# Two gated Flamingo layers: gated attention, quantised FFN, time-warping alignment, MoE

A Trainium2 kernel in Tile, and a series of changes to it. Each change is traced through the code, then its result is given.

The kernel keeps `X`, `CT`, `CD` and all weights in the `keep` pool for its whole run, and each phase opens its own pools in an `ExitStack` and closes them at the end. The first layer runs gated attention over 32 batches and then an FFN on values rounded to integers; matrix products go to PSUM, and VectorE and ScalarE evacuate them. The second layer writes a distance matrix to `d_dram`, runs a time-warping recurrence over it in row chunks, walks the path backwards through `DV`, and adds the aligned context to `X`. A last phase finds a top-k threshold for the expert gates bit by bit, applies eight experts and stores `X` to `out`. Every ordering between engines and DMAs comes from dependencies recorded on the tiles; the code sets no semaphore itself.

## The inputs

The reference program's inputs, by name, type and shape:

~~~text
x: float32 [32, 128, 128]
ctx_1024: float32 [32, 128, 128]
g_xattn: float32 [2]
g_ffn: float32 [2]
L0_xattn_ifgate_w: float32 [16, 384]
L0_xattn_ifgate_b: float32 [16]
L0_xattn_outnorm_w: float32 [128]
L0_ffn_W1: float32 [512, 128]
L0_ffn_b1: float32 [512]
L0_ffn_W2: float32 [128, 512]
L0_ffn_b2: float32 [128]
L1_ffn_gate_weight: float32 [8, 128]
L1_ffn_w1: float32 [8, 512, 128]
L1_ffn_b1: float32 [8, 512]
L1_ffn_w2: float32 [8, 128, 512]
L1_ffn_b2: float32 [8, 128]
~~~

## The kernel

This version passes the check below.

~~~python
from contextlib import ExitStack
import concourse.bass as bass
import concourse.tile as tile
from concourse import mybir
from concourse.masks import make_identity
from concourse._compat import with_exitstack
F32 = mybir.dt.float32
BF16 = mybir.dt.bfloat16
I32 = mybir.dt.int32
U8 = mybir.dt.uint8
AF = mybir.ActivationFunctionType
ALU = mybir.AluOpType
AX = mybir.AxisListType
PSUM = bass.MemoryType.PSUM
DRAM = bass.MemoryType.DRAM
P = 128
B = 32
S = 128
D = 128
NH = 8
DH = 16
HID = 512
NC = HID // P
E = 8
KTH = 4 * 128 * 6
GB = 4
NG = B // GB
HW = 32
MAGIC = 12582912.0
BIG = 1e30
CHUNKS = tuple((16 * k, 16) for k in range(7)) + ((112, 8), (120, 8))
@with_exitstack
def tile_flamingo_gated(
    ctx: ExitStack,
    tc: tile.TileContext,
    x: bass.AP,
    ctx_t: bass.AP,
    ctx_d: bass.AP,
    g_xattn: bass.AP,
    g_ffn: bass.AP,
    ifg_w: bass.AP,
    ifg_b: bass.AP,
    outnorm_w: bass.AP,
    w1: bass.AP,
    b1: bass.AP,
    w2: bass.AP,
    b2: bass.AP,
    gate_w: bass.AP,
    mw1: bass.AP,
    mb1: bass.AP,
    mw2: bass.AP,
    mb2: bass.AP,
    out: bass.AP,
):
    nc = tc.nc
    def pool(stack, name, bufs=1, space=None):
        kw = {} if space is None else {"space": space}
        return stack.enter_context(tc.tile_pool(name=name, bufs=bufs, **kw))
    def new(p, shape, dt, tag, bufs=None):
        kw = {} if bufs is None else {"bufs": bufs}
        return p.tile(shape, dt, tag=tag, name=tag, **kw)
    keep = pool(ctx, "keep")
    dram = pool(ctx, "dram", space=DRAM)
    X = new(keep, [P, B, D], F32, "X")
    CT = new(keep, [P, B, D], F32, "CT")
    CD = new(keep, [P, B, S], F32, "CD")
    wg = new(keep, [P, 3, 2 * NH], F32, "wg")
    gb = new(keep, [P, 2 * NH], F32, "gb")
    onw = new(keep, [P, D], F32, "onw")
    gx = new(keep, [P, 2], F32, "gx")
    gf = new(keep, [P, 2], F32, "gf")
    w1s = new(keep, [P, HID], F32, "w1s")
    w2s = new(keep, [P, NC, D], F32, "w2s")
    b1s = new(keep, [P, NC], F32, "b1s")
    b2s = new(keep, [P, D], F32, "b2s")
    gws = new(keep, [P, E], F32, "gws")
    mw1s = new(keep, [P, E, HID], F32, "mw1s")
    mw2s = new(keep, [P, E, NC, D], F32, "mw2s")
    mb1s = new(keep, [P, E, NC], F32, "mb1s")
    mb2s = new(keep, [E, D], F32, "mb2s")
    for q in range(4):
        nc.sync.dma_start(out=X[:, 8 * q : 8 * q + 8, :], in_=x[:, 8 * q : 8 * q + 8, :])
        nc.scalar.dma_start(out=CD[:, 8 * q : 8 * q + 8, :], in_=ctx_d[:, 8 * q : 8 * q + 8, :])
    nc.gpsimd.dma_start(out=wg, in_=ifg_w)
    nc.gpsimd.dma_start(out=gb, in_=ifg_b.to_broadcast([P, 2 * NH]))
    nc.gpsimd.dma_start(out=gx, in_=g_xattn.to_broadcast([P, 2]))
    nc.gpsimd.dma_start(out=gf, in_=g_ffn.to_broadcast([P, 2]))
    nc.gpsimd.dma_start(out=onw, in_=outnorm_w.to_broadcast([P, D]))
    nc.gpsimd.dma_start(out=b2s, in_=b2.to_broadcast([P, D]))
    for q in range(4):
        nc.sync.dma_start(out=CT[:, 8 * q : 8 * q + 8, :], in_=ctx_t[:, 8 * q : 8 * q + 8, :])
    nc.sync.dma_start(out=w1s, in_=w1)
    nc.sync.dma_start(out=w2s, in_=w2)
    nc.sync.dma_start(out=b1s, in_=b1)
    nc.sync.dma_start(out=gws, in_=gate_w)
    nc.sync.dma_start(out=mb1s, in_=mb1)
    nc.sync.dma_start(out=mb2s, in_=mb2)
    nc.sync.dma_start(out=mw1s, in_=mw1)
    nc.sync.dma_start(out=mw2s, in_=mw2)
    ident = new(keep, [P, P], F32, "ident")
    make_identity(nc, ident)
    identb = new(keep, [P, P], BF16, "identb")
    nc.vector.tensor_copy(identb, ident)
    ones = new(keep, [P, P], F32, "ones")
    nc.gpsimd.memset(ones, 1.0)
    onesb = new(keep, [P, P], BF16, "onesb")
    nc.gpsimd.memset(onesb, 1.0)
    one_c = new(keep, [P, 1], F32, "one_c")
    nc.gpsimd.memset(one_c, 1.0)
    magic_c = new(keep, [P, 1], F32, "magic_c")
    nc.gpsimd.memset(magic_c, MAGIC)
    tgx = new(keep, [P, 2], F32, "tgx")
    nc.scalar.activation(tgx, gx, AF.Tanh)
    tgf = new(keep, [P, 2], F32, "tgf")
    nc.scalar.activation(tgf, gf, AF.Tanh)
    def inv_sqrt(p, v, n, tag):
        s = new(p, [P, n], F32, tag + "_s", bufs=2)
        nc.scalar.activation(s, v, AF.Sqrt)
        r = new(p, [P, n], F32, tag + "_r", bufs=2)
        nc.vector.reciprocal(r, s)
        nc.vector.tensor_mul(r, v, r)
        nc.vector.tensor_add(r, r, s)
        nc.vector.tensor_scalar(r, r, 0.5, None, ALU.mult)
        nc.vector.reciprocal(r, r)
        return r
    def layernorm_transposed(take):
        with ExitStack() as st:
            lp = pool(st, "ln", bufs=2)
            lps = pool(st, "lnps", bufs=2, space=PSUM)
            for q in range(4):
                xq = X[:, 8 * q : 8 * q + 8, :]
                part = new(lp, [P, 8, 8], F32, "part")
                nm = new(lp, [P, 8], F32, "nm")
                def row_sums(v):
                    nc.vector.tensor_reduce(
                        part, v.rearrange("p b (k e) -> p b k e", e=D // 8), AX.X, ALU.add
                    )
                    nc.vector.tensor_reduce(nm, part, AX.X, ALU.add)
                row_sums(xq)
                nc.vector.tensor_scalar(nm, nm, -1.0 / D, None, ALU.mult)
                xc = new(lp, [P, 8, D], F32, "xc")
                nc.vector.tensor_tensor(
                    xc, xq, nm.unsqueeze(2).to_broadcast([P, 8, D]), ALU.add
                )
                xsq = new(lp, [P, 8, D], F32, "xsq")
                nc.scalar.activation(xsq, xc, AF.Square)
                row_sums(xsq)
                ve = new(lp, [P, 8], F32, "ve")
                nc.vector.tensor_scalar(ve, nm, 1.0 / D, 1e-5, ALU.mult, ALU.add)
                r = inv_sqrt(lp, ve, 8, "lnr")
                for h in range(2):
                    tp = new(lps, [P, GB, S], F32, "tp")
                    for i in range(GB):
                        j = GB * h + i
                        y = new(lp, [P, D], F32, "y", bufs=4)
                        nc.vector.tensor_scalar(y, xc[:, j, :], r[:, j : j + 1], None, ALU.mult)
                        nc.tensor.transpose(tp[:, i, :], y, ident)
                    take(2 * q + h, tp)
    def max_everywhere(p, psp, stat, n, tag):
        row = new(psp, [n, P], F32, tag + "_row", bufs=1)
        nc.tensor.transpose(row, stat, ident)
        red = new(p, [n, 1], F32, tag + "_red")
        nc.vector.tensor_reduce(red, row, AX.X, ALU.max)
        dg = new(p, [n, n], F32, tag + "_dg")
        nc.vector.tensor_scalar(dg, ident[:n, :n], red, None, ALU.mult)
        bc = new(psp, [P, n], F32, tag + "_bc", bufs=1)
        nc.tensor.matmul(bc, lhsT=ones[:n, :], rhs=dg, start=True, stop=True)
        got = new(p, [P, n], F32, tag)
        nc.vector.tensor_copy(got, bc)
        return got
    def affine_scale(p, mm, tag):
        sc = new(p, [P, 1], F32, tag + "_sc")
        nc.vector.tensor_tensor(sc, mm[:, 0:1], mm[:, 1:2], ALU.add)
        nc.vector.tensor_scalar(sc, sc, 1.0 / 255.0, 1e-8, ALU.mult, ALU.max)
        inv = new(p, [P, 1], F32, tag + "_inv")
        nc.vector.reciprocal(inv, sc)
        zp = new(p, [P, 1], F32, tag + "_zp")
        nc.vector.tensor_scalar(zp, mm[:, 1:2], inv, 300.0, ALU.mult, ALU.min)
        nc.vector.tensor_scalar(zp, zp, -300.0, MAGIC, ALU.max, ALU.add)
        nc.vector.tensor_scalar(zp, zp, MAGIC, -128.0, ALU.subtract, ALU.add)
        nc.vector.tensor_scalar(zp, zp, -128.0, 127.0, ALU.max, ALU.min)
        lo = new(p, [P, 1], F32, tag + "_lo")
        nc.vector.tensor_scalar(lo, zp, -1.0, MAGIC - 128.0, ALU.mult, ALU.add)
        hi = new(p, [P, 1], F32, tag + "_hi")
        nc.vector.tensor_scalar(hi, zp, -1.0, MAGIC + 127.0, ALU.mult, ALU.add)
        return sc, inv, lo, hi
    w1q = new(keep, [P, HID], BF16, "w1q")
    w2q = new(keep, [P, NC, D], BF16, "w2q")
    wsc = new(keep, [P, 2], F32, "wsc")
    with ExitStack() as st:
        wp = pool(st, "wq")
        wps = pool(st, "wqps", space=PSUM)
        w2f = w2s.rearrange("p c d -> p (c d)")
        w2qf = w2q.rearrange("p c d -> p (c d)")
        wst = new(wp, [P, 2], F32, "wst")
        nc.vector.tensor_reduce(wst[:, 0:1], w1s, AX.X, ALU.max, apply_absolute_value=True)
        nc.vector.tensor_reduce(wst[:, 1:2], w2f, AX.X, ALU.max, apply_absolute_value=True)
        wmx = max_everywhere(wp, wps, wst, 2, "wmx")
        nc.vector.tensor_scalar(wsc, wmx, 1.0 / 127.0, 1e-8, ALU.mult, ALU.max)
        winv = new(wp, [P, 2], F32, "winv")
        nc.vector.reciprocal(winv, wsc)
        for k, (src, dst) in enumerate(((w1s, w1q), (w2f, w2qf))):
            t = new(wp, [P, HID], F32, "wtmp")
            nc.vector.tensor_scalar(t, src, winv[:, k : k + 1], 127.0, ALU.mult, ALU.min)
            nc.vector.tensor_scalar(t, t, -127.0, MAGIC, ALU.max, ALU.add)
            nc.vector.tensor_scalar(dst, t, MAGIC, None, ALU.subtract)
    with ExitStack() as st:
        ap = pool(st, "attn")
        YT = new(ap, [P, B, S], F32, "YT")
        layernorm_transposed(
            lambda g, tp: nc.scalar.copy(YT[:, GB * g : GB * g + GB, :], tp)
        )
        wkv = new(ap, [P, 2 * NH], F32, "wkv")
        nc.vector.tensor_add(wkv, wg[:, 1, :], wg[:, 2, :])
        gain = new(ap, [P, D], F32, "gain")
        nc.vector.tensor_scalar(gain, onw, 1.0, tgx[:, 0:1], ALU.add, ALU.mult)
        vas = []
        for k in range(2):
            va = new(ap, [P, 8 * NH, HW], F32, f"va{k}")
            nc.gpsimd.memset(va, 0.0)
            nc.gpsimd.memset(va[:, :, DH : DH + 1], 1.0)
            vas.append(va)
        mcol = new(ap, [P, NH], F32, "mcol")
        nc.gpsimd.memset(mcol, 1.0)
        nc.gpsimd.affine_select(
            out=mcol, in_=mcol, compare_op=ALU.is_ge, fill=0.0, base=0,
            pattern=[[-DH, NH]], channel_multiplier=1,
        )
        nc.gpsimd.affine_select(
            out=mcol, in_=mcol, compare_op=ALU.is_ge, fill=0.0, base=DH - 1,
            pattern=[[DH, NH]], channel_multiplier=-1,
        )
        tri = new(ap, [P, P], F32, "tri")
        nc.gpsimd.memset(tri, 1.0)
        nc.gpsimd.affine_select(
            out=tri, in_=tri, compare_op=ALU.is_ge, fill=0.0, base=0,
            pattern=[[1, P]], channel_multiplier=-1,
        )
        mneg = new(ap, [P, 4, P], BF16, "mneg")
        nc.gpsimd.memset(mneg, 0.0)
        nc.gpsimd.affine_select(
            out=mneg, in_=mneg, compare_op=ALU.is_ge, fill=-BIG, base=0,
            pattern=[[0, 4], [1, P]], channel_multiplier=-1,
        )
        ind = new(ap, [40, NH, P], F32, "ind")
        nc.gpsimd.memset(ind[32:40], 1.0)
        nc.gpsimd.affine_select(
            out=ind[32:40], in_=ind[32:40], compare_op=ALU.is_equal, fill=0.0, base=0,
            pattern=[[-1, NH], [0, P]], channel_multiplier=1,
        )
        rbs = []
        for k in range(2):
            rb = new(ap, [P, NH, P], F32, f"rb{k}")
            nc.gpsimd.memset(rb, 0.0)
            nc.gpsimd.memset(rb[0:8], 1.0)
            nc.gpsimd.affine_select(
                out=rb[0:8], in_=rb[0:8], compare_op=ALU.is_equal, fill=0.0, base=0,
                pattern=[[-1, NH], [0, P]], channel_multiplier=1,
            )
            rbs.append(rb)
        LT = new(ap, [P, B, S], F32, "LT")
        nc.gpsimd.memset(LT, 0.0)
        nc.gpsimd.memset(LT[32:40], -1.0)
        EM = new(ap, [P, B, NH], F32, "EM")
        g_dram = new(dram, [B, NH, S], F32, "g_dram")
        m_dram = new(dram, [B, NH, S], F32, "m_dram")
        with ExitStack() as st2:
            gp = pool(st2, "gates")
            gps = pool(st2, "gatesps", space=PSUM)
            pre = new(gps, [P, B, 2 * NH], F32, "pre")
            for b in range(B):
                nc.tensor.matmul(pre[:, b, :], lhsT=YT[:, b, :], rhs=wg[:, 0, :], start=True, stop=False)
                nc.tensor.matmul(pre[:, b, :], lhsT=CD[:, b, :], rhs=wkv, start=False, stop=True)
            th = new(gp, [P, B, 2 * NH], F32, "th")
            nc.vector.tensor_tensor(
                th, pre, gb.unsqueeze(1).to_broadcast([P, B, 2 * NH]), ALU.add
            )
            nc.scalar.activation(th, th, AF.Tanh, scale=1.0 / 15.0)
            sp = new(gp, [P, B, NH], F32, "sp")
            nc.scalar.activation(sp, th[:, :, NH : 2 * NH], AF.Exp, scale=-15.0)
            nc.scalar.activation(sp, sp, AF.Ln, bias=one_c)
            cs = new(gps, [P, B, NH], F32, "cs")
            nc.tensor.matmul(
                cs.rearrange("p b h -> p (b h)"), lhsT=tri,
                rhs=sp.rearrange("p b h -> p (b h)"), start=True, stop=True,
            )
            g = new(gp, [P, B, NH], F32, "g")
            nc.vector.scalar_tensor_tensor(g, th[:, :, 0:NH], 15.0, cs, ALU.mult, ALU.add)
            css = new(gp, [P, B * NH], F32, "css")
            nc.vector.tensor_copy(css, cs.rearrange("p b h -> p (b h)"))
            gf2 = g.rearrange("p b h -> p (b h)")
            gt_ps = new(gps, [P, 2, P], F32, "gt_ps")
            gt = new(gp, [P, 2, S], F32, "gt")
            mx = new(gp, [P, 2, S], F32, "mx")
            for k in range(2):
                nc.tensor.transpose(gt_ps[:, k, :], gf2[:, k * P : (k + 1) * P], ident)
            nc.vector.tensor_copy(gt, gt_ps)
            for k in range(2):
                nc.vector.tensor_tensor_scan(
                    mx[:, k, :], gt[:, k, :], gt[:, k, :], -3e38, ALU.max, ALU.max
                )
            nc.sync.dma_start(
                out=g_dram.rearrange("(k b) h t -> (b h) k t", k=2), in_=gt
            )
            nc.sync.dma_start(
                out=m_dram.rearrange("(k b) h t -> (b h) k t", k=2), in_=mx
            )
            mt_ps = new(gps, [P, 2, P], F32, "mt_ps")
            for k in range(2):
                nc.tensor.transpose(mt_ps[:, k, :], mx[:, k, :], ident)
            em = EM.rearrange("p b h -> p (b h)")
            nc.vector.tensor_sub(em, css, mt_ps.rearrange("p k t -> p (k t)"))
            nc.scalar.activation(em, em, AF.Exp)
            nc.sync.dma_start(out=LT[0:8], in_=g_dram.rearrange("b h t -> h b t"))
        ms = new(ap, [P, B, NH], F32, "ms")
        with ExitStack() as st2:
            hp = pool(st2, "heads", bufs=2)
            p_bi = pool(st2, "p_bi", bufs=2, space=PSUM)
            p_sc = pool(st2, "p_sc", bufs=2, space=PSUM)
            p_at = pool(st2, "p_at", bufs=2, space=PSUM)
            p_av = pool(st2, "p_av", bufs=2, space=PSUM)
            for b in range(B):
                if b % 8 == 0:
                    mr = new(hp, [40, 8, S], F32, "mr")
                    nc.sync.dma_start(
                        out=mr[32:40],
                        in_=m_dram[b : b + 8].rearrange("b h t -> h b t"),
                    )
                    va = vas[b // 8 % 2]
                    nc.gpsimd.tensor_copy(
                        va[:, :, 0:DH],
                        CT[:, b : b + 8, :].rearrange("p b (h e) -> p (b h) e", e=DH),
                    )
                rb = rbs[b % 2]
                nc.gpsimd.tensor_tensor(
                    rb[32:40],
                    mr[32:40, b % 8, :].unsqueeze(1).to_broadcast([8, NH, S]),
                    ind[32:40],
                    ALU.mult,
                )
                qm = new(hp, [P, NH, S], F32, "qm")
                for h in range(NH):
                    nc.vector.tensor_scalar(qm[:, h, :], YT[:, b, :], mcol[:, h : h + 1], None, ALU.mult)
                if b % 2 == 0:
                    av = new(p_av, [P, 2 * NH, HW], F32, "av")
                for hf in range(2):
                    heads = slice(4 * hf, 4 * hf + 4)
                    bi = new(p_bi, [P, 4, S], F32, "bi")
                    nc.tensor.matmul(
                        bi, lhsT=LT[:, b, :], rhs=rb[:, heads, :], start=True, stop=False
                    )
                    nc.tensor.matmul(bi, lhsT=identb, rhs=mneg, start=False, stop=True)
                    dm = new(hp, [P, 4, S], F32, "dm", bufs=3)
                    nc.scalar.activation(dm, bi, AF.Exp)
                    sc = new(p_sc, [P, 4, S], F32, "sc")
                    nc.tensor.matmul(sc, lhsT=CD[:, b, :], rhs=qm[:, heads, :], start=True, stop=True)
                    sm = new(hp, [P, 4, S], F32, "sm", bufs=3)
                    nc.vector.scalar_tensor_tensor(sm, sc, 0.25, dm, ALU.mult, ALU.mult)
                    at = new(p_at, [P, S], F32, "at")
                    for j in range(4):
                        nc.tensor.matmul(
                            at[HW * j : HW * (j + 1), :],
                            lhsT=va[:, b % 8 * NH + 4 * hf + j, :],
                            rhs=sm[:, j, :],
                            start=True,
                            stop=True,
                        )
                    ats = new(hp, [P, S], F32, "ats")
                    nc.scalar.copy(ats, at)
                    h0 = b % 2 * NH + 4 * hf
                    nc.tensor.transpose(
                        av[:, h0 : h0 + 4, :].rearrange("p h e -> p (h e)"), ats, ident
                    )
                if b % 2 == 1:
                    pair = slice(b - 1, b + 1)
                    den = new(hp, [P, 2 * NH], F32, "den")
                    nc.vector.scalar_tensor_tensor(
                        den, av[:, :, DH], -1.0, EM[:, pair, :].rearrange("p b h -> p (b h)"),
                        ALU.mult, ALU.max,
                    )
                    nc.vector.tensor_tensor(den, av[:, :, DH], den, ALU.max)
                    nc.vector.tensor_scalar(den, den, 5e-5, None, ALU.add)
                    nc.vector.reciprocal(den, den)
                    nc.vector.tensor_tensor(
                        YT[:, pair, :].rearrange("p b (h e) -> p (b h) e", e=DH),
                        av[:, :, 0:DH],
                        den.unsqueeze(2).to_broadcast([P, 2 * NH, DH]),
                        ALU.mult,
                    )
                if b % 8 == 7:
                    grp = slice(b - 7, b + 1)
                    sq = new(hp, [P, 8 * NH, DH], F32, "sq", bufs=1)
                    nc.gpsimd.tensor_mul(
                        sq.rearrange("p a e -> p (a e)"),
                        YT[:, grp, :].rearrange("p b d -> p (b d)"),
                        YT[:, grp, :].rearrange("p b d -> p (b d)"),
                    )
                    nc.vector.tensor_reduce(
                        ms[:, grp, :].rearrange("p b h -> p (b h)"), sq, AX.X, ALU.add
                    )
            msf = ms.rearrange("p b h -> p (b h)")
            nc.vector.tensor_scalar(msf, msf, 1.0 / DH, 1e-6, ALU.mult, ALU.add)
            rr = inv_sqrt(hp, msf, B * NH, "rms").rearrange("p (b h) -> p b h", h=NH)
            for q in range(4):
                grp = slice(8 * q, 8 * q + 8)
                hv = YT[:, grp, :].rearrange("p b (h e) -> p (b h) e", e=DH)
                nc.vector.tensor_tensor(
                    hv,
                    hv,
                    rr[:, grp, :].rearrange("p b h -> p (b h)").unsqueeze(2).to_broadcast([P, 8 * NH, DH]),
                    ALU.mult,
                )
                nc.gpsimd.tensor_mul(
                    YT[:, grp, :], YT[:, grp, :], gain.unsqueeze(1).to_broadcast([P, 8, D])
                )
                nc.vector.tensor_add(X[:, grp, :], X[:, grp, :], YT[:, grp, :])
    with ExitStack() as st:
        fp = pool(st, "ffn")
        fps = pool(st, "ffnps", space=PSUM)
        XQ = new(fp, [P, B * S], BF16, "XQ")
        HT = new(fp, [P, NC, B * S], F32, "HT")
        YT = new(fp, [P, B, S], F32, "YTf")
        xst = new(fp, [P, 2, NG], F32, "xst")
        def take(g, tp):
            nc.scalar.copy(YT[:, GB * g : GB * g + GB, :], tp)
            v = YT[:, GB * g : GB * g + GB, :].rearrange("p b s -> p (b s)")
            nc.vector.tensor_reduce(xst[:, 0, g : g + 1], v, AX.X, ALU.max)
            nc.vector.tensor_reduce(xst[:, 1, g : g + 1], v, AX.X, ALU.min, negate=True)
        layernorm_transposed(take)
        xs2 = new(fp, [P, 2], F32, "xs2")
        nc.vector.tensor_reduce(xs2, xst, AX.X, ALU.max)
        mm = max_everywhere(fp, fps, xs2, 2, "mmx")
        sx, inv, lo, hi = affine_scale(fp, mm, "qx")
        s1 = new(fp, [P, 1], F32, "s1")
        nc.vector.tensor_mul(s1, sx, wsc[:, 0:1])
        b2g = new(fp, [P, D], F32, "b2g")
        nc.vector.tensor_scalar(b2g, b2s, tgf[:, 0:1], None, ALU.mult)
        for q in range(4):
            nc.gpsimd.tensor_add(
                X[:, 8 * q : 8 * q + 8, :],
                X[:, 8 * q : 8 * q + 8, :],
                b2g.unsqueeze(1).to_broadcast([P, 8, D]),
            )
        hst = new(fp, [P, 2, 4 * NC], F32, "hst")
        with ExitStack() as st2:
            p_h = pool(st2, "p_h", bufs=2, space=PSUM)
            for n in range(4):
                for k in range(2):
                    blk = YT[:, 8 * n + 4 * k : 8 * n + 4 * k + 4, :].rearrange("p b s -> p (b s)")
                    nc.scalar.activation(blk, blk, AF.Identity, bias=magic_c, scale=inv)
                    nc.vector.tensor_scalar(blk, blk, lo, hi, ALU.max, ALU.min)
                    o = 1024 * n + 512 * k
                    nc.vector.tensor_scalar(XQ[:, o : o + 512], blk, MAGIC, None, ALU.subtract)
                for c in range(NC):
                    ph = new(p_h, [P, 2, 512], F32, "ph")
                    for k in range(2):
                        o = 1024 * n + 512 * k
                        nc.tensor.matmul(
                            ph[:, k, :], lhsT=w1q[:, c * P : (c + 1) * P], rhs=XQ[:, o : o + 512],
                            start=True, stop=True,
                        )
                    hb = HT[:, c, 1024 * n : 1024 * n + 1024]
                    nc.scalar.activation(
                        hb, ph.rearrange("p k s -> p (k s)"), AF.Gelu, bias=b1s[:, c : c + 1], scale=s1
                    )
                    o = NC * n + c
                    nc.vector.tensor_reduce(hst[:, 0, o : o + 1], hb, AX.X, ALU.max)
                    nc.vector.tensor_reduce(hst[:, 1, o : o + 1], hb, AX.X, ALU.min, negate=True)
        hs2 = new(fp, [P, 2], F32, "hs2")
        nc.vector.tensor_reduce(hs2, hst, AX.X, ALU.max)
        mm = max_everywhere(fp, fps, hs2, 2, "mmh")
        sh, inv, lo, hi = affine_scale(fp, mm, "qh")
        s2 = new(fp, [P, 1], F32, "s2")
        nc.vector.tensor_mul(s2, sh, wsc[:, 1:2])
        nc.vector.tensor_mul(s2, s2, tgf[:, 0:1])
        with ExitStack() as st2:
            hqp = pool(st2, "hq", bufs=2)
            p_o = pool(st2, "p_o", bufs=2, space=PSUM)
            for n in range(NG):
                blk = HT[:, :, 512 * n : 512 * n + 512]
                nc.scalar.activation(blk, blk, AF.Identity, bias=magic_c, scale=inv)
                nc.vector.tensor_scalar(blk, blk, lo, hi, ALU.max, ALU.min)
                hq = new(hqp, [P, NC, 512], BF16, "hqt")
                nc.vector.tensor_scalar(hq, blk, MAGIC, None, ALU.subtract)
                po = new(p_o, [P, GB, D], F32, "po")
                for i in range(GB):
                    for c in range(NC):
                        nc.tensor.matmul(
                            po[:, i, :], lhsT=hq[:, c, i * S : (i + 1) * S], rhs=w2q[:, c, :],
                            start=(c == 0), stop=(c == NC - 1),
                        )
                xb = X[:, GB * n : GB * n + GB, :]
                nc.vector.scalar_tensor_tensor(xb, po, s2, xb, ALU.mult, ALU.add)
    d_dram = new(dram, [B, S, S], F32, "d_dram")
    with ExitStack() as st:
        dp = pool(st, "dist")
        dps = pool(st, "distps", bufs=2, space=PSUM)
        aa = new(dp, [P, B], F32, "aa")
        for q in range(4):
            grp = slice(8 * q, 8 * q + 8)
            sq = new(dp, [P, 8, D], F32, "csq", bufs=2)
            nc.gpsimd.tensor_mul(sq, CT[:, grp, :], CT[:, grp, :])
            nc.vector.tensor_reduce(aa[:, grp], sq, AX.X, ALU.add)
        def take(g, tp):
            ym2 = new(dp, [P, GB, S], F32, "ym2", bufs=2)
            nc.scalar.activation(ym2, tp, AF.Copy, scale=-2.0)
            ysq = new(dp, [P, GB, S], F32, "ysq", bufs=2)
            nc.scalar.activation(ysq, tp, AF.Square)
            d2 = new(dps, [P, GB, S], F32, "d2")
            nc.tensor.matmul(d2, lhsT=ones, rhs=ysq, start=True, stop=False)
            for i in range(GB):
                nc.tensor.matmul(
                    d2[:, i, :], lhsT=CD[:, GB * g + i, :], rhs=ym2[:, i, :],
                    start=False, stop=(i == GB - 1),
                )
            dd = new(dp, [P, GB, S], F32, "dd", bufs=3)
            for i in range(GB):
                b = GB * g + i
                nc.vector.tensor_scalar(
                    dd[:, i, :], d2[:, i, :], aa[:, b : b + 1], 0.0, ALU.add, ALU.max
                )
            nc.scalar.activation(dd, dd, AF.Sqrt)
            nc.sync.dma_start(
                out=d_dram[GB * g : GB * g + GB].rearrange("b i j -> i b j"), in_=dd
            )
        layernorm_transposed(take)
    with ExitStack() as st:
        wp = pool(st, "warp", bufs=2)
        w1p = pool(st, "warp1")
        w_ps = pool(st, "warpps", space=PSUM)
        jota = new(w1p, [P, S], F32, "jota")
        nc.gpsimd.iota(
            jota, pattern=[[1, S]], base=0, channel_multiplier=0,
            allow_small_or_imprecise_dtypes=True,
        )
        DV = new(w1p, [B, S, S], BF16, "DV")
        prev = None
        queues = (nc.sync, nc.scalar, nc.sync, nc.scalar)
        for r0, n in CHUNKS:
            dc = new(wp, [B, 16, S], F32, "dc")[:, 0:n, :]
            nc.sync.dma_start(out=dc, in_=d_dram[:, r0 : r0 + n, :])
            ru = new(wp, [B, 17, 2, S + 4], F32, "ru")
            nc.gpsimd.memset(ru[:, :, :, S : S + 4], 0.0)
            if prev is None:
                nc.gpsimd.memset(ru[:, 0, :, 0 : S + 1], BIG)
                nc.gpsimd.memset(ru[:, 1 : n + 1, 0, 0:1], BIG)
                nc.vector.memset(ru[:, 0, 0, 0:1], 0.0)
            else:
                nc.gpsimd.memset(ru[:, 1 : n + 1, 0, 0:1], BIG)
                nc.vector.tensor_copy(ru[:, 0, :, 0 : S + 1], prev)
            for r in range(n):
                u = ru[:, r + 1, 1, 0:S]
                nc.vector.tensor_tensor(u, ru[:, r, 0, 1 : S + 1], ru[:, r, 0, 0:S], ALU.min)
                nc.vector.tensor_tensor_scan(
                    ru[:, r + 1, 0, 1 : S + 1], u, dc[:, r, :], BIG, ALU.min, ALU.add
                )
            prev = ru[:, n, :, 0 : S + 1]
            m = n // 4
            rb = new(wp, [P, 5, 2, S + 4], F32, "rblk")
            for q in range(4):
                queues[q].dma_start(
                    out=rb[32 * q : 32 * q + 32, 0 : m + 1], in_=ru[:, q * m : q * m + m + 1]
                )
            up = rb[:, 0:m, 0, 1 : S + 1]
            diag = rb[:, 0:m, 0, 0:S]
            left = rb[:, 1 : m + 1, 0, 0:S]
            least = rb[:, 1 : m + 1, 1, 0:S]
            def block(tag):
                return new(wp, [P, 4, S], BF16, tag)[:, 0:m, :]
            dg, to, lf, tv, vv, dv = (block(t) for t in ("dg", "to", "lf", "tv", "vv", "dv"))
            nc.vector.tensor_tensor(dg, diag, up, ALU.is_le)
            nc.vector.scalar_tensor_tensor(
                to, dg, -0.5, jota.unsqueeze(1).to_broadcast([P, m, S]), ALU.mult, ALU.add
            )
            nc.vector.tensor_tensor(lf, left, least, ALU.is_lt)
            nc.vector.scalar_tensor_tensor(tv, lf, 0.5, to, ALU.is_lt, ALU.mult)
            nc.vector.tensor_tensor_scan(
                vv.rearrange("p r j -> p (r j)"), lf.rearrange("p r j -> p (r j)"),
                tv.rearrange("p r j -> p (r j)"), 0.0, ALU.mult, ALU.add,
            )
            nc.gpsimd.memset(dv[:, :, 0:1], 0.0)
            nc.vector.tensor_tensor(dv[:, :, 1:S], vv[:, :, 1:S], vv[:, :, 0 : S - 1], ALU.subtract)
            for q in range(4):
                queues[q].dma_start(
                    out=DV[:, r0 + q * m : r0 + q * m + m, :], in_=dv[32 * q : 32 * q + 32]
                )
        vw = new(w1p, [B, S + 1], F32, "vw")
        nc.vector.memset(vw[:, 0:1], 0.0)
        nc.vector.memset(vw[:, S : S + 1], float(S - 1))
        for i in range(S - 1, 0, -1):
            hit = new(wp, [B, S], BF16, "hit")
            nc.vector.scalar_tensor_tensor(
                hit, jota[0:B], vw[:, i + 1 : i + 2], DV[:, i, :], ALU.is_le, ALU.mult,
                accum_out=vw[:, i : i + 1],
            )
        ends_ps = new(w_ps, [P, 2, B], F32, "ends_ps")
        nc.tensor.transpose(ends_ps[:, 0, :], vw[:, 0:S], ident[0:B, 0:B])
        nc.tensor.transpose(ends_ps[:, 1, :], vw[:, 1 : S + 1], ident[0:B, 0:B])
        ends = new(w1p, [P, 2, B], F32, "ends")
        nc.vector.tensor_copy(ends, ends_ps)
        p_x = pool(st, "p_x", bufs=2, space=PSUM)
        for g in range(NG):
            px = new(p_x, [P, GB, D], F32, "px")
            for i in range(GB):
                b = GB * g + i
                ge = new(wp, [P, S], BF16, "ge")
                nc.vector.tensor_scalar(ge, jota, ends[:, 0, b : b + 1], None, ALU.is_ge)
                pt = new(wp, [P, S], F32, "pt", bufs=4)
                nc.vector.scalar_tensor_tensor(
                    pt, jota, ends[:, 1, b : b + 1], ge, ALU.is_le, ALU.mult
                )
                nc.tensor.matmul(px[:, i, :], lhsT=pt, rhs=CT[:, b, :], start=True, stop=True)
            xb = X[:, GB * g : GB * g + GB, :]
            nc.vector.scalar_tensor_tensor(xb, px, tgx[:, 1:2], xb, ALU.mult, ALU.add)
    with ExitStack() as st:
        mp = pool(st, "moe")
        YT = new(mp, [P, B, S], F32, "YTm")
        layernorm_transposed(
            lambda g, tp: nc.scalar.copy(YT[:, GB * g : GB * g + GB, :], tp)
        )
        GA = new(mp, [P, B, E], F32, "GA")
        with ExitStack() as st2:
            kp = pool(st2, "kth", bufs=2)
            k1 = pool(st2, "kth1")
            kps = pool(st2, "kthps", bufs=2, space=PSUM)
            lg_ps = new(kps, [P, B, E], F32, "lg_ps", bufs=1)
            for b in range(B):
                nc.tensor.matmul(lg_ps[:, b, :], lhsT=YT[:, b, :], rhs=gws, start=True, stop=True)
            lg = new(k1, [P, B * E], F32, "lg")
            nc.vector.tensor_copy(lg, lg_ps.rearrange("p b e -> p (b e)"))
            n_all = B * S * E
            junk = new(k1, [P, B * E], BF16, "junk")
            def total(src, thr, op):
                cnt = new(kp, [P, 1], BF16, "cnt")
                nc.vector.tensor_scalar(junk, src, thr, None, op, ALU.add, accum_out=cnt)
                tot = new(kps, [P, 1], F32, "tot")
                nc.tensor.matmul(tot, lhsT=onesb, rhs=cnt, start=True, stop=True)
                return tot
            neg = new(k1, [P, 1], F32, "neg")
            nc.vector.tensor_scalar(neg, total(lg, 0.0, ALU.is_lt), float(KTH), None, ALU.is_ge)
            sgn = new(k1, [P, 1], F32, "sgn")
            nc.vector.tensor_scalar(sgn, neg, -2.0, 1.0, ALU.mult, ALU.add)
            need = new(k1, [P, 1], F32, "need")
            rest = n_all - KTH + 1
            nc.vector.tensor_scalar(need, neg, float(KTH - rest), float(rest), ALU.mult, ALU.add)
            z = new(k1, [P, B * E], F32, "z")
            nc.vector.tensor_scalar(z, lg, sgn, None, ALU.mult)
            cur = new(k1, [P, 1], I32, "cur")
            nc.vector.memset(cur, 0)
            for bit in range(30, -1, -1):
                cand = new(kp, [P, 1], I32, "cand")
                nc.vector.tensor_scalar(cand, cur, 1 << bit, None, ALU.bitwise_or)
                tot = total(z, cand.bitcast(F32), ALU.is_ge)
                ok = new(kp, [P, 1], I32, "ok")
                nc.vector.tensor_scalar(ok, tot, need, None, ALU.is_ge)
                nc.vector.copy_predicated(cur, ok, cand)
            thr = new(k1, [P, 1], F32, "thr")
            nc.vector.tensor_mul(thr, cur.bitcast(F32), sgn)
            ga = GA.rearrange("p b e -> p (b e)")
            nc.vector.scalar_tensor_tensor(ga, lg, thr, lg, ALU.is_ge, ALU.mult)
            nc.vector.tensor_scalar(ga, ga, tgf[:, 1:2], None, ALU.mult)
            for g in range(NG):
                gt_ps = new(kps, [E, GB, S], F32, "gt_ps")
                for i in range(GB):
                    nc.tensor.transpose(gt_ps[:, i, :], GA[:, GB * g + i, :], ident)
                gt = new(kp, [E, GB, S], F32, "gt")
                nc.scalar.copy(gt, gt_ps)
                pb = new(kps, [P, GB, D], F32, "pb")
                for i in range(GB):
                    nc.tensor.matmul(pb[:, i, :], lhsT=gt[:, i, :], rhs=mb2s, start=True, stop=True)
                xb = X[:, GB * g : GB * g + GB, :]
                nc.vector.tensor_add(xb, xb, pb)
        hp = pool(st, "moeh", bufs=3)
        p_h = pool(st, "p_mh", bufs=4, space=PSUM)
        p_o = pool(st, "p_mo", bufs=3, space=PSUM)
        for g in range(NG):
            tok = YT[:, GB * g : GB * g + GB, :].rearrange("p b s -> p (b s)")
            for e in range(E):
                hT = new(hp, [P, NC, GB * S], F32, "hT")
                for c in range(NC):
                    ph = new(p_h, [P, GB * S], F32, "mph")
                    nc.tensor.matmul(
                        ph, lhsT=mw1s[:, e, c * P : (c + 1) * P], rhs=tok, start=True, stop=True
                    )
                    nc.scalar.activation(hT[:, c, :], ph, AF.Gelu_apprx_tanh, bias=mb1s[:, e, c : c + 1])
                po = new(p_o, [P, GB, D], F32, "mpo")
                for i in range(GB):
                    for c in range(NC):
                        nc.tensor.matmul(
                            po[:, i, :], lhsT=hT[:, c, i * S : (i + 1) * S], rhs=mw2s[:, e, c, :],
                            start=(c == 0), stop=(c == NC - 1),
                        )
                for i in range(GB):
                    b = GB * g + i
                    nc.vector.scalar_tensor_tensor(
                        X[:, b, :], po[:, i, :], GA[:, b, e : e + 1], X[:, b, :], ALU.mult, ALU.add
                    )
            nc.sync.dma_start(
                out=out[:, GB * g : GB * g + GB, :], in_=X[:, GB * g : GB * g + GB, :]
            )
def kernel(**inputs):
    import numpy as np
    import concourse.bacc as bacc
    from concourse.bass_utils import run_bass_kernel_spmd
    a = {k: np.asarray(v) for k, v in inputs.items()}
    ctx = a["ctx_1024"]
    arrays = {
        "x": a["x"].transpose(1, 0, 2),
        "ctx_t": ctx.transpose(1, 0, 2),
        "ctx_d": ctx.transpose(2, 0, 1),
        "g_xattn": a["g_xattn"].reshape(1, 2),
        "g_ffn": a["g_ffn"].reshape(1, 2),
        "ifg_w": a["L0_xattn_ifgate_w"].reshape(2 * NH, 3, D).transpose(2, 1, 0),
        "ifg_b": a["L0_xattn_ifgate_b"].reshape(1, 2 * NH),
        "outnorm_w": a["L0_xattn_outnorm_w"].reshape(1, D),
        "w1": a["L0_ffn_W1"].transpose(1, 0),
        "b1": a["L0_ffn_b1"].reshape(NC, P).transpose(1, 0),
        "w2": a["L0_ffn_W2"].reshape(D, NC, P).transpose(2, 1, 0),
        "b2": a["L0_ffn_b2"].reshape(1, D),
        "gate_w": a["L1_ffn_gate_weight"].transpose(1, 0),
        "mw1": a["L1_ffn_w1"].transpose(2, 0, 1),
        "mb1": a["L1_ffn_b1"].reshape(E, NC, P).transpose(2, 0, 1),
        "mw2": a["L1_ffn_w2"].reshape(E, D, NC, P).transpose(3, 0, 2, 1),
        "mb2": a["L1_ffn_b2"],
    }
    arrays = {f"in_{k}": np.ascontiguousarray(v) for k, v in arrays.items()}
    nc = bacc.Bacc("TRN2", target_bir_lowering=False, num_devices=1)
    args = [
        nc.dram_tensor(k, v.shape, mybir.dt.from_np(v.dtype), kind="ExternalInput").ap()
        for k, v in arrays.items()
    ]
    args.append(nc.dram_tensor("out_x", (S, B, D), F32, kind="ExternalOutput").ap())
    with tile.TileContext(nc) as tc:
        tile_flamingo_gated(tc, *args)
    r = run_bass_kernel_spmd(nc, [arrays], core_ids=[0])
    return np.ascontiguousarray(r.results[0]["out_x"].transpose(1, 0, 2))
~~~

## The check

Each version is built for the chip and then run in the instruction-level simulator with its race detector on. The run must end, and the outputs must be finite and agree with the reference within bounds. A version can fail by a data race (a PSUM bank conflict among them), a semaphore race, a deadlock, NaN or inf, wrong values, a read of memory that it has not written, or a refusal by the build. The simulator fills memory that was never written with NaN and refuses most reads of bytes that still belong to an earlier tile. Tile gives a tile its slot at its first write; tiles of one tag take their slots in the order in which the code first writes them, while other ready work may be reordered; a deadlock over slots is found when the kernel is built.

## Change 1, to the kernel above

~~~diff
--- before.py
+++ after.py
@@ -28,7 +28,7 @@
 HW = 32
 MAGIC = 12582912.0
 BIG = 1e30
-CHUNKS = tuple((16 * k, 16) for k in range(7)) + ((112, 8), (120, 8))
+CHUNKS = ((0, 32), (32, 32), (64, 32), (96, 16), (112, 16))
 @with_exitstack
 def tile_flamingo_gated(
     ctx: ExitStack,
@@ -537,9 +537,9 @@
         prev = None
         queues = (nc.sync, nc.scalar, nc.sync, nc.scalar)
         for r0, n in CHUNKS:
-            dc = new(wp, [B, 16, S], F32, "dc")[:, 0:n, :]
+            dc = new(wp, [B, 32, S], F32, "dc")[:, 0:n, :]
             nc.sync.dma_start(out=dc, in_=d_dram[:, r0 : r0 + n, :])
-            ru = new(wp, [B, 17, 2, S + 4], F32, "ru")
+            ru = new(wp, [B, 33, 2, S + 4], F32, "ru")
             nc.gpsimd.memset(ru[:, :, :, S : S + 4], 0.0)
             if prev is None:
                 nc.gpsimd.memset(ru[:, 0, :, 0 : S + 1], BIG)
@@ -556,7 +556,7 @@
                 )
             prev = ru[:, n, :, 0 : S + 1]
             m = n // 4
-            rb = new(wp, [P, 5, 2, S + 4], F32, "rblk")
+            rb = new(wp, [P, 9, 2, S + 4], F32, "rblk")
             for q in range(4):
                 queues[q].dma_start(
                     out=rb[32 * q : 32 * q + 32, 0 : m + 1], in_=ru[:, q * m : q * m + m + 1]
@@ -566,7 +566,7 @@
             left = rb[:, 1 : m + 1, 0, 0:S]
             least = rb[:, 1 : m + 1, 1, 0:S]
             def block(tag):
-                return new(wp, [P, 4, S], BF16, tag)[:, 0:m, :]
+                return new(wp, [P, 8, S], BF16, tag)[:, 0:m, :]
             dg, to, lf, tv, vv, dv = (block(t) for t in ("dg", "to", "lf", "tv", "vv", "dv"))
             nc.vector.tensor_tensor(dg, diag, up, ALU.is_le)
             nc.vector.scalar_tensor_tensor(
~~~

This replaces the nine entries of `CHUNKS` with five of 32 or 16 rows and enlarges `dc`, `ru`, `rblk` and the six `block` tiles to match. Two things are to be checked: whether the enlarged `warp` tiles, at two buffers each, fit in SBUF beside `keep` and `warp1`, and whether the row blocks copied through `rblk` and `dv` cover every row of `DV` exactly once.

`wp = pool(st, "warp", bufs=2)` gives most tags two slots. Per partition `dc` takes 32*128*4 = 16,384 bytes, `ru` 33*2*132*4 = 34,848, `rblk` 9*2*132*4 = 9,504, the six `block` tiles 6*2,048 = 12,288, and `hit` and `ge` 256 each. That is 73,536 bytes, or 147,072 for two slots; four `pt` slots of 512 bytes make 149,120, which is 145.6 KiB. `keep` stays open: `X`, `CT`, `CD`, `mw1s` and `mw2s` at 16 KiB each plus 9.7 KiB of smaller tiles, 89.7 KiB in all. The Trainium skill, page "SBUF — State Buffer", leaves about 208 KiB per partition after the DMA scratch, so 118.3 KiB remain. `warp` alone exceeds that by 27 KiB, before `warp1` is placed.

The row blocks are in order. `m` is 8 for three chunks and 4 for two, so `r0 + q * m` covers rows 0 to 95 in eights and 96 to 127 in fours, each row once, and nine `rblk` slots hold `m + 1`. The build has no room for `warp`.

Verdict: the build refuses it.

Result: the version was refused by the build.

~~~text
ValueError: Not enough space for pool "warp" with 145.625 kb per partition, max_allocated=0 in MemoryType.SB. There was 118.1875 kb per partition left
  Pool allocated at kernel.py:58
  line 734, in kernel: tile_flamingo_gated(tc, *args)
~~~

## Change 2, to the kernel above

~~~diff
--- before.py
+++ after.py
@@ -556,7 +556,7 @@
                 )
             prev = ru[:, n, :, 0 : S + 1]
             m = n // 4
-            rb = new(wp, [P, 5, 2, S + 4], F32, "rblk")
+            rb = new(wp, [P, 9, 2, S + 4], F32, "rblk")
             for q in range(4):
                 queues[q].dma_start(
                     out=rb[32 * q : 32 * q + 32, 0 : m + 1], in_=ru[:, q * m : q * m + m + 1]
~~~

This enlarges the `rblk` tile from five row slots to nine and leaves `CHUNKS` and every access to the tile as they were. Two things are to be checked: whether the `warp` pool with two larger `rblk` buffers fits in SBUF beside `keep` and `warp1`, and whether every row read through `up`, `diag`, `left` and `least` lies within the rows the four DMAs write.

Per partition `rblk` becomes 9*2*132*4 = 9,504 bytes. With `dc` at 8,192, `ru` at 17,952, six `block` tiles at 6,144, and `hit` and `ge` at 512 together, one set is 42,304 bytes; two sets and the four `pt` slots of 512 make 86,656, or 84.63 KiB. `warp1` holds `jota` 512, `DV` 32,768, `vw` 516 padded to 544, and `ends` 256, which is 33.28 KiB. `keep` holds 89.66 KiB. The sum is 207.56 KiB, inside the 208 KiB that the Trainium skill, page "SBUF — State Buffer", gives as 224 less 16 of DMA scratch. The earlier phases' stacks are closed, so nothing else occupies SBUF.

`m = n // 4` is 4 or 2. Each DMA writes rows `0 : m + 1` on 32 partitions, and the four values of `q` fill all 128. `up` and `diag` read rows 0 to `m - 1`; `left` and `least` read rows 1 to `m`. The added slots, 5 to 8, are never written and never read.

Verdict: it passes the check.

Result: the version passed the check.

## Change 3, to the kernel above

~~~diff
--- before.py
+++ after.py
@@ -596,10 +596,26 @@
         ends_ps = new(w_ps, [P, 2, B], F32, "ends_ps")
         nc.tensor.transpose(ends_ps[:, 0, :], vw[:, 0:S], ident[0:B, 0:B])
         nc.tensor.transpose(ends_ps[:, 1, :], vw[:, 1 : S + 1], ident[0:B, 0:B])
-        ends = new(w1p, [P, 2, B], F32, "ends")
+        ends = new(keep, [P, 2, B], F32, "ends")
         nc.vector.tensor_copy(ends, ends_ps)
+    with ExitStack() as st:
+        mp = pool(st, "moe")
+        lp = pool(st, "last", bufs=2)
+        kp = pool(st, "kth", bufs=2)
+        hp = pool(st, "moeh", bufs=3)
+        yp = pool(st, "moey")
         p_x = pool(st, "p_x", bufs=2, space=PSUM)
-        for g in range(NG):
+        p_k = pool(st, "p_k", space=PSUM)
+        p_h = pool(st, "p_mh", bufs=3, space=PSUM)
+        p_o = pool(st, "p_mo", bufs=2, space=PSUM)
+        YT = new(mp, [P, B, S], F32, "YTm")
+        GA = new(mp, [P, B * E], F32, "GA")
+        lg = new(mp, [P, B * E], F32, "lg")
+        z = new(mp, [P, B * E], F32, "z")
+        junk = new(mp, [P, B * E], BF16, "junk")
+        def aligned(g):
+            grp = slice(GB * g, GB * g + GB)
+            xb = X[:, grp, :]
             px = new(p_x, [P, GB, D], F32, "px")
             for i in range(GB):
                 b = GB * g + i
~~~

This moves `ends` into `keep`, closes the warp stack after it, opens a stack of MoE pools and tiles, and turns the loop over `px` into a function `aligned(g)`. Two things are to be checked: whether the scaled `px` of every group is still added into `X` before the layernorm that follows, and whether `wp` and `jota` are still open wherever the body of `aligned` is traced.

The only line that adds the aligned context is `nc.vector.scalar_tensor_tensor(xb, px, tgx[:, 1:2], xb, ALU.mult, ALU.add)`. It stood in `for g in range(NG):`, which traced it for eight groups. It now stands in the body of `def aligned(g):`, and no line in the kernel calls `aligned`. The stack that holds the definition ends right after it, and the next stack opens a second `moe` pool and goes straight to `layernorm_transposed`. None of the eight additions is traced, so that layernorm reads `X` without the term `tgx[:, 1:2]` times `px`.

`wp` and `jota` belong to the warp stack, which closes after `ends` is copied, so the body names a tile and a pool already released. This second fault is not met, because a body that is never called traces no `ge`, `pt` or `px`.

`ends` is computed and left unused. The gate logits, the threshold and the residual all start from the incomplete `X`, and the final DMAs store wrong values in `out`.

Verdict: it gives wrong values.

Result: the version gave wrong values.

~~~text
output 0 (32, 128, 128): relative error 7.565e-01 (under 2e-2 is asked for); farthest at (0, 5, 124): -16.409618377685547 for 19.76167106628418
~~~

## Change 4, to the kernel above

~~~diff
--- before.py
+++ after.py
@@ -528,7 +528,7 @@
         wp = pool(st, "warp", bufs=2)
         w1p = pool(st, "warp1")
         w_ps = pool(st, "warpps", space=PSUM)
-        jota = new(w1p, [P, S], F32, "jota")
+        jota = new(keep, [P, S], F32, "jota")
         nc.gpsimd.iota(
             jota, pattern=[[1, S]], base=0, channel_multiplier=0,
             allow_small_or_imprecise_dtypes=True,
~~~

This allocates `jota` from the `keep` pool in place of `w1p`, with the same shape, type and `iota` fill. Two things are to be checked: whether every phase still fits in SBUF with `jota` held in `keep` for the whole kernel, and whether each read of `jota` in the warp phase comes after the `iota` that writes it.

`jota` is 128*4 = 512 bytes per partition. `keep` grows from 89.66 to 90.16 KiB, leaving 117.84 of 208 KiB in every phase. Attention needs `attn` 64.09 plus `heads` 37.13, together 101.22 KiB. The FFN needs `ffn` 89.31, chiefly the 64 KiB `HT`, plus `ln` 18.75, together 108.06 KiB. The warp phase needs `warp` 76.38 plus `warp1`, which falls to 32.78 without `jota`, together 109.16 KiB. The weight-rounding, distance and MoE phases hold much less. Each sum is below 117.84, so every phase fits.

One instruction writes `jota`: `nc.gpsimd.iota`, traced at the head of the warp phase. The reads follow it in the code: `to` in the chunk loop, `hit` through `jota[0:B]`, then `ge` and `pt`. All run on VectorE, and the dependency recorded on the tile makes each wait for the GpSimd write. No other `keep` tile carries the tag `jota`, so its single slot is not handed on, and `keep` closes after the last of these reads.

Verdict: it passes the check.

Result: the version passed the check.

## Change 5, to the kernel above

~~~diff
--- before.py
+++ after.py
@@ -566,7 +566,7 @@
             left = rb[:, 1 : m + 1, 0, 0:S]
             least = rb[:, 1 : m + 1, 1, 0:S]
             def block(tag):
-                return new(wp, [P, 4, S], BF16, tag)[:, 0:m, :]
+                return new(wp, [P, 8, S], BF16, tag)[:, 0:m, :]
             dg, to, lf, tv, vv, dv = (block(t) for t in ("dg", "to", "lf", "tv", "vv", "dv"))
             nc.vector.tensor_tensor(dg, diag, up, ALU.is_le)
             nc.vector.scalar_tensor_tensor(
~~~

This enlarges the six BF16 tiles made by `block` from four rows to eight and keeps the slice to `m` rows. Two things are to be checked: whether the `warp` pool with two buffers of each larger tile fits in SBUF beside `keep` and `warp1`, and whether the flattened scan into `vv` reads only rows of `lf` and `tv` already written for the current chunk.

A `block` tile grows from 4*128*2 = 1,024 bytes per partition to 2,048, and there are six tags with two slots each. `warp` then holds `dc` 8,192, `ru` 17,952, `rblk` 5,280, the six blocks 12,288, and `hit` and `ge` 512 together: 44,224 bytes, 88,448 for two slots, and 90,496 with the four `pt` slots, or 88.38 KiB. `keep` holds 89.66 KiB. The Trainium skill, page "SBUF — State Buffer", leaves about 208 KiB after the DMA scratch, so 29.97 KiB remain for `warp1`. That pool needs `jota` 512, `DV` 128*128*2 = 32,768, `vw` 544 and `ends` 256, which is 33.28 KiB. `warp` finds its place and `warp1` is 3.3 KiB short.

The scan itself is in order. `block` still returns `[:, 0:m, :]`, with `m` 4 or 2, and `lf` and `tv` are written over exactly those rows before the scan flattens them. Rows beyond `m` are never read. The refusal comes from space alone, at `warp1`.

Verdict: the build refuses it.

Result: the version was refused by the build.

~~~text
ValueError: Not enough space for pool "warp1" with 33.28125 kb per partition, max_allocated=0 in MemoryType.SB. There was 29.8125 kb per partition left
  Pool allocated at kernel.py:58
  line 734, in kernel: tile_flamingo_gated(tc, *args)
~~~
